# A change to a kernel

A Trainium2 kernel in raw Bass. Each change is traced through the code before it is run; then its result is given, and at the end why.

## The inputs

The reference program's inputs, by name, type and shape:

~~~text
L0_attn_representations: float32 [2, 1024, 128]
L0_attn_Wc: float32 [1280, 128]
L0_attn_bc: float32 [1280]
L0_attn_Wo: float32 [128, 1024]
L0_attn_bo: float32 [128]
L0_ffn_Wg: float32 [8, 128]
L0_ffn_W1: float32 [8, 256, 128]
L0_ffn_W2: float32 [8, 256, 128]
L0_ffn_W3: float32 [8, 128, 256]
L1_attn_a_params: float32 [64]
L1_attn_B_w: float32 [128, 128]
L1_attn_C_w: float32 [128, 128]
L1_attn_D: float32 [128]
L1_ffn_gate_w: float32 [8, 128]
L1_ffn_expert_bias: float32 [8]
L1_ffn_w1: float32 [8, 128, 352]
L1_ffn_w2: float32 [8, 352, 128]
L1_ffn_w3: float32 [8, 128, 352]
L2_attn_Wqkv: float32 [384, 128]
L2_attn_Wproj: float32 [128, 128]
L2_attn_bproj: float32 [128]
L2_ffn_tile_sigs: float32 [8, 32]
L2_ffn_W: float32 [8, 128, 128]
L2_ffn_b: float32 [8, 128]
L3_attn_weight_q: float32 [128, 128]
L3_attn_weight_k: float32 [128, 128]
L3_attn_weight_v: float32 [128, 128]
L3_attn_theta: float32 [128]
L3_ffn_Wg: float32 [128, 8]
L3_ffn_bg: float32 [8]
L3_ffn_W1: float32 [8, 128, 512]
L3_ffn_b1: float32 [8, 512]
L3_ffn_W2: float32 [8, 512, 128]
L3_ffn_b2: float32 [8, 128]
~~~

## The kernel

This version passes the check below. Parts that the changes do not touch are left out, as marked.

~~~python
from contextlib import ExitStack
import numpy as np
import concourse.bass as bass
from concourse import mybir
ALU = mybir.AluOpType
ACT = mybir.ActivationFunctionType
AX = mybir.AxisListType
F32 = mybir.dt.float32
BF16 = mybir.dt.bfloat16
U32 = mybir.dt.uint32
T = 2048
NT = T // 128
NC = 4
CW = 512
NE = 8
EPS = 1e-5
# ... lines 17 to 29 stand in the diff
                  ("wg3", 8), ("th", 1), ("asc", 1), ("dcol", 1), ("bp", 1), ("eb", 8), ("bg", 8),
# ... lines 31 to 41 left out
EARLY = (1, 2, 4, 6, 8, 9)
SCHED = [(g, pr, hf, kt) for g in range(NQ) for pr in range(2) for hf in range(2) for kt in range(8)]
# ... lines 44 to 50 stand in the diff
NG = len(GROUPS)
COPIES = [1 if layer == 3 else 2 for layer, _ in GROUPS]
NTG = [(n * 1024 + NE * (TILE - 1)) // TILE for n in COPIES]
FIRST = [sum(NTG[:q]) for q in range(NG + 1)]
# ... lines 55 to 59 left out
LANES_A = [
# ... lines 61 to 67 left out
    [(78, "gather", 0)],
# ... lines 69 to 75 stand in the diff
    [(71, "end2", 0), (0, "ln", 3, 0)],
# ... lines 77 to 106 left out
    def then_inc(self, *_):
        return self
# ... lines 109 to 111 left out
    def wait_ge(self, sem, value):
        if self.e is not None and self.past.get(id(sem), 0) < value:
            self.e.wait_ge(sem, value)
            self.past[id(sem)] = value
    def mm(self, o, l, r, start=True, stop=True):
        return self.e.matmul(o, l, r, start=start, stop=stop) if self.e else Nothing()
    def tr(self, o, i, idn):
        return self.e.transpose(o, i, idn) if self.e else Nothing()
    def tt(self, o, a, b, op):
        return self.e.tensor_tensor(o, a, b, op) if self.e else Nothing()
    def ts(self, o, a, s0, s1, op0, op1=None):
        if not self.e:
            return Nothing()
        return self.e.tensor_scalar(o, a, s0, None, op0) if op1 is None else self.e.tensor_scalar(o, a, s0, s1, op0, op1)
    def stt(self, o, a, s, b, op0, op1):
        return self.e.scalar_tensor_tensor(out=o, in0=a, scalar=s, in1=b, op0=op0, op1=op1) if self.e else Nothing()
    def red(self, o, a, op, negate=False):
        if not self.e:
            return Nothing()
        return self.e.tensor_reduce(o, a, AX.X, op, negate=True) if negate else self.e.tensor_reduce(o, a, AX.X, op)
    def cp(self, o, a):
        return self.e.tensor_copy(o, a) if self.e else Nothing()
    def rec(self, o, a):
        return self.e.reciprocal(o, a) if self.e else Nothing()
# ... lines 136 to 139 left out
    def scan(self, o, a, b, init, op0, op1):
        return self.e.tensor_tensor_scan(o, a, b, init, op0, op1) if self.e else Nothing()
    def memset(self, o, v):
        return self.e.memset(o, v) if self.e else Nothing()
    def acp(self, o, a):
        return self.e.copy(o, a) if self.e else Nothing()
    def af(self, o, a, fn, **kw):
        return self.e.activation(o, a, fn, **kw) if self.e else Nothing()
    def dma(self, o, i):
        return self.e.dma_start(o, i) if self.e else Nothing()
# ... lines 150 to 160 left out
        e8 = nc.values_load(index, engines=[mybir.EngineType.SP], min_val=0, max_val=NE - 1,
                            skip_runtime_bounds_check_because="the number is held to the last expert where it is made")
# ... lines 163 to 165 left out
        self.new, self.sems, self.place, self.bank = sem, {}, {}, {}
# ... lines 167 to 176 left out
    def up(self, *keys, by=1):
        name = keys[0][0]
        self.n[name] = self.n.get(name, 0) + by
        self.named(name, self.n[name], [k for k in keys if len(k) > 1])
        return self.sem(name), by
    def landed(self, *keys):
        return self.up(*keys, by=16)
    def at(self, *key):
        name, n = self.place.get(key, ("none", 0))
        return self.sem(name), n
    def last(self, name):
        return self.sem(name), self.n.get(name, 0)
    def take(self, ring):
        i = self.turn.get(ring, 0)
        self.turn[ring] = i + 1
        return ring[i % len(ring)]
    def vacant(self, b):
        return self.sem(f"bank{b}_empty"), self.n.get(f"bank{b}_full", 0)
    def filled(self, b, *keys):
        name = f"bank{b}_full"
        self.n[name] = self.n.get(name, 0) + 1
        self.named(name, self.n[name], keys)
        for k in keys:
            self.bank[k] = b
        return self.sem(name), 1
    def emptied(self, key, *keys):
        name, n = self.place[key]
        self.named(name.replace("full", "empty"), n, keys)
        return self.sem(name.replace("full", "empty")), 1
# ... lines 206 to 216 left out
        for _ in range(n if isinstance(n, int) else n[args[0]]):
# ... lines 218 to 232 left out
def _program(nc, A, out, ctx):
# ... lines 234 to 238 left out
    up, landed, at, last = marks.up, marks.landed, marks.at, marks.last
    take, vacant, filled, emptied, bank = marks.take, marks.vacant, marks.filled, marks.emptied, marks.bank
    ps = ctx.enter_context(nc.psum_tensor("ps", [128, 8, CW], F32))
    cf = sb("cf", [128, CF_KEPT])
    cb = sb("cb", [128, CB_N], BF16)
    xs = sb("xs", [128, NT, 128])
    xnT = sb("xnT", [128, T])
    gT = sb("gT", [128, T])
# ... lines 247 to 249 left out
    def C(name):
        o, n = CF_COLS[name]
# ... lines 252 to 258 stand in the diff
    def v3(ap, k):
        return ap.rearrange("p (t k) -> p t k", k=k)
    def bc8(ap):
        return ap.unsqueeze(2).to_broadcast([128, ap.shape[1], 8])
    SM = [0]
    def sm(n):
# ... lines 265 to 270 left out
    gs, g1, g3, oh1, oh2 = (sm(128) for _ in range(5))
    spread0 = sm(64).bitcast(BF16)
    r1, r2, r3, mn_, mt_ = sm(16), sm(16), sm(16), sm(32), sm(32)
# ... lines 274 to 290 left out
    psum_sb = sb("psum_sb", [128, 2048])
# ... lines 292 to 298 left out
    wA = sb("wA", [128, 1280 + 1024])
# ... lines 300 to 303 left out
    bv, bvr = psum_sb[:, 0:1024], psum_sb[:, 1024:2048]
# ... lines 305 to 308 left out
    xsort = [nc.dram_tensor(f"xsort{h}", [NTG[0] * TILE, 128], F32).ap() for h in range(2)]
    ysort = [nc.dram_tensor(f"ysort{h}", [NTG[0] * TILE, 128], F32).ap() for h in range(2)]
    rt = sb("rt", [128, 768])
# ... lines 312 to 315 left out
    pr1 = [area(20400 + 2048 * k, 2048) for k in range(2)]
    pr2 = [area(24496 + 2048 * k, 2048) for k in range(2)]
    pe_sb = pr2[0][0:32, 0:1024]
    qkv = [area(28592 + 384 * k, 384) for k in range(2)]
    sc2 = [area(29360 + 256 * k, 256) for k in range(2)]
    st2 = [area(29872 + 64 * k, 64) for k in range(2)]
    gTT2 = osb_[:, 0:512].bitcast(BF16)
# ... lines 323 to 338 left out
    def M(name):
        o_, n_ = MISC_COLS[name]
        return wA[:, o_:o_ + n_]
    def lnbuf(layer, c):
# ... lines 343 to 352 stand in the diff
    gate3 = [rt[:, 681 + 8 * h:689 + 8 * h] for h in range(2)]
    gap0 = [rt[:, 697 + 8 * h:705 + 8 * h] for h in range(2)]
# ... lines 355 to 372 left out
    def buf(name, J):
        ring = (early if J < FIRST[2] else late)[name]
        return ring[J % len(ring)]
    def weights(J):
        return w_early[J % NW0] if J < FIRST[2] else w_late[(J - FIRST[2]) % NW]
    def w_in(J):
        return f"wa_in{J % NW0}" if J < FIRST[2] else f"w_in{(J - FIRST[2]) % NW}"
    def cols(c):
        return slice(CW * c, CW * c + CW)
# ... lines 382 to 385 left out
    def xtiles(c):
        return xs[:, 4 * c:4 * c + 4, :]
# ... lines 388 to 392 left out
        g, pr, hf, _ = SCHED[8 * u]
        return g, hf, pr, 1024 * (g // 4) + 512 * hf
    def searched(i):
        done = min(i + sum(j < i for j in EARLY), 16 * (NBL - 1))
# ... lines 397 to 402 left out
    def feed_forward(moe, groups):
        slot = 0
        for q in groups:
            while slot < START[q]:
                slot += 1
                yield
# ... lines 409 to 416 stand in the diff
        return [every[i:i + n] for i in range(0, len(every), n)]
    def tensor_program(pe):
        ring = [(5, 6, 7)]
        def ln(layer, c):
            for _ in range(2):
                yield
            buf = lnbuf(layer, c)
            b = take(ring[0])
            pe.wait_ge(*vacant(b))
# ... lines 426 to 589 left out
        def tables():
            for k, (l, r) in enumerate(((M("bw"), C("ft")), (M("bw"), C("jft")), (C("fi"), M("cw")),
                                        (C("fij"), M("cw")))):
# ... lines 593 to 598 stand in the diff
            pe.wait_ge(*vacant(b))
            pe.mm(ps[:, b, 0:1], C("sm")[0:64, :], M("asc")[0:64, :]).then_inc(*filled(b, ("omega", 0)))
        def rec(c):
            x_ = xnT[:, cols(c)]
            pe.wait_ge(*at("xn", 1, c))
            pe.wait_ge(*at("mat_sb", 3))
            for k, w_ in enumerate((wt, wjt)):
                b = take(ring[0])
                pe.wait_ge(*vacant(b))
                pe.mm(ps[:, b, :], w_, x_).then_inc(*filled(b, ("bu", c, k)))
                yield
            yield
            yield
            b = take(ring[0])
            pe.wait_ge(*vacant(b))
            pe.wait_ge(*at("rec_dve", c, "states"))
            pe.mm(ps[:, b, :], gt_, bb_[c % 2], stop=False)
            pe.mm(ps[:, b, :], gjt, bj_[c % 2], start=False).then_inc(*filled(b, ("y1", c)))
        def position():
# ... lines 618 to 624 left out
            ins.then_inc(*filled(b, ("pscore", 0)))
            yield
            split_transposes(8, 0, ("pos",))
        def ffn2(c):
# ... lines 629 to 639 stand in the diff
                if e8 >= 1:
                    p = e8 - 1
# ... lines 642 to 650 left out
            ins.then_inc(*filled(5, ("ffn", 2, c)))
        def tile(i):
            k = i % 2
# ... lines 654 to 660 stand in the diff
            pe.wait_ge(*vacant(b))
            pe.wait_ge(*at(f"tile{k}_pool", i, "out"))
            pe.tr(ps[:, b, 0:128], ot2[k], ident).then_inc(*filled(b, ("tileT", i)))
# ... lines 664 to 701 left out
        def route(q):
            layer, h = GROUPS[q]
            n = 8 * COPIES[q]
            b = take(ring[0])
            pe.wait_ge(*vacant(b))
            pe.wait_ge(*(at("wg0_in", 0) if layer == 0 else at("misc_in", 0)))
            pe.wait_ge(*at("xn", layer, 2 * h))
            pe.wait_ge(*at("xn", layer, 2 * h + 1))
            for j in range(8):
                i0 = 1024 * h + 128 * j
# ... lines 712 to 726 stand in the diff
                b = take(ring[0])
                pe.wait_ge(*vacant(b))
                pe.wait_ge(*at(f"xsort_in{J % 3}", J))
                x_ = buf("xin", J)
# ... lines 731 to 741 left out
            def up(J, part):
                b = 2 * part if layer == 1 else 2 * (J % 2) + part
                pe.wait_ge(*vacant(b))
                pe.wait_ge(*at("xT_sb", J))
                pe.wait_ge(*at(w_in(J), J))
                for f in range(3 if layer == 1 else 2):
                    o = 384 * part + 128 * f if layer == 1 else 256 * part + 128 * f
                    ins = pe.mm(ps[:, b + f // 2, TILE * (f % 2):TILE * (f % 2) + TILE], weights(J)[:, o:o + 128],
                                buf("xT", J))
                ins.then_inc(*filled(b, ("hidden_ps", J, part)))
            def down(J):
                n, o = ((2, 512), (3, 768), None, (4, 512))[layer]
                pe.wait_ge(*vacant(4))
                pe.wait_ge(*at("hid_act" if layer == 3 else "hid_dve", J))
                for f in range(n):
                    ins = pe.mm(ps[:, 4, 0:TILE], weights(J)[:, o + 128 * f:o + 128 * f + 128],
                                buf("hid", J)[:, TILE * f:TILE * f + TILE], start=f == 0, stop=f == n - 1)
                ins.then_inc(*filled(4, ("yT", J)))
            J0 = FIRST[q]
            x_turned(J0)
            for j in range(nt + 1):
                if j >= 2:
# ... lines 764 to 772 left out
                yield
            y_turned(J0 + nt - 1)
            yield
        def feed():
            ring[0] = (6, 7)
            yield from feed_forward(moe, range(2, NG))
        stages = {"ln": ln, "qk": qk, "v": v, "max0": max0, "tail0": tail0,
                  "end0": end0, "end1": end1, "end2": end2, "tables": tables, "rec": rec, "position": position,
                  "ffn2": ffn2, "tile": tile, "att3": att3, "end3": end3, "route": route}
# ... lines 782 to 784 left out
    def vector_program(dve):
        def ln(layer, c):
# ... lines 787 to 955 left out
            dve.tt(xtiles(c), xtiles(c), v3(ps[:, bank["delta", layer, c], :], 128), ALU.add).then_inc(
                *emptied(("delta", layer, c), ("x", layer + 1, c)))
        def end0(c):
# ... lines 959 to 963 left out
            if not under_attention(1, c):
                dve.wait_ge(*at(t, c, "leaky"))
                dve.tt(a, a, xnT[:, cols(c)], ALU.add).then_inc(*up((t,), ("end0", c, "joined")))
# ... lines 967 to 983 stand in the diff
            dve.wait_ge(*at("proj2", c))
            dve.wait_ge(*at("ffn_act", 2, c))
            if c > 0:
                dve.wait_ge(*at("delta", 2, c - 1))
# ... lines 988 to 1111 left out
        def tile(i):
            k = i % 2
            t = f"tile{k}_dve"
            s, mx, ls = sc2[k], st2[k][:, 0:16], st2[k][:, 16:32]
# ... lines 1116 to 1124 stand in the diff
            dve.wait_ge(*at(t, i, "scores"))
            dve.red(mx, s3_, ALU.max, negate=True).then_inc(*up((t, i, "max")))
# ... lines 1127 to 1143 left out
        def att3(c):
# ... lines 1145 to 1158 left out
            for jb in range(nb):
# ... lines 1160 to 1167 left out
                dve.tt(scb[jb % 4][:, i0:512], ps[:, bank["sc3", c, jb], i0:512], dt_sb[:, d0:d0 + 512 - i0],
# ... lines 1169 to 1262 stand in the diff
                n = 512 if layer == 0 else 768
                dve.wait_ge(*at("silu", J))
                dve.wait_ge(*at("hidden_ps", J, 1))
                if J >= 2:
                    dve.wait_ge(*at("yT", J - 2))
                dve.tt(buf("hid", J)[:, 0:n], buf("sil", J)[:, 0:n], two_banks(bank["hidden_ps", J, 1], n),
                       ALU.mult).then_inc(*emptied(("hidden_ps", J, 1), ("hid_dve", J)))
            def y_out(J):
                dve.wait_ge(*at("yT", J))
                if J >= 2:
                    dve.wait_ge(*at("yrow", J - 2))
                dve.cp(buf("yT", J), ps[:, 4, 0:TILE]).then_inc(*emptied(("yT", J), ("yT_sb", J)))
            def rows(J):
                dve.wait_ge(*at("yrow", J))
                if J >= 2:
                    dve.wait_ge(*at(f"ysort_out{J % 2}", J - 2))
                src = ps[:, bank["yrow", J], 0:TILE]
# ... lines 1280 to 1326 left out
    def scalar_program(act):
# ... lines 1328 to 1429 left out
        def tile(i):
            k, c = i % 2, i // 4
# ... lines 1432 to 1438 stand in the diff
            act.af(sc2[k], sc2[k], ACT.Exp, scale=0.125).then_inc(*up(("tile_act", i, "exp")))
            for _ in range(3):
# ... lines 1441 to 1450 left out
        def att3(c):
# ... lines 1452 to 1463 left out
            act.wait_ge(*(at("x", 2, 2 + c) if c < 2 else at("delta", 3, c - 2)))
# ... lines 1465 to 1488 stand in the diff
                    else:
                        act.wait_ge(*at("recip_in1", 31))
                        act.wait_ge(*at("sum", 31))
                    act.af(scaled1[h][:, 1024 * k + 128 * i:1024 * k + 128 * i + 128],
                           lnbuf(1, 2 * h + i // 4)[:, 128 * (i % 4):128 * (i % 4) + 128], ACT.Copy,
                           scale=gate1[h][:, 8 * k + i:8 * k + i + 1]).then_inc(*up(("scaled_rows", q, k, i)))
                yield
        def moe(q):
            layer, nt, J0 = GROUPS[q][0], NTG[q], FIRST[q]
# ... lines 1498 to 1534 left out
        def gather(q):
            layer, h = GROUPS[q]
            for k in range(2):
# ... lines 1538 to 1545 left out
                elif layer == 1:
                    act.wait_ge(*at("rows_sum", 1, c))
                    act.af(gT[:, cols(c)], gT[:, cols(c)], ACT.Silu).then_inc(*up(("gather_act",), ("ffn_rows", 1, c)))
                else:
# ... lines 1550 to 1556 stand in the diff
        def feed():
            yield from feed_forward(moe, range(2, NG))
# ... lines 1559 to 1568 left out
    def pool_program(pool):
# ... lines 1570 to 1649 left out
        def end0(c):
# ... lines 1651 to 1655 left out
            pool.tt(a, a, xnT[:, cols(c)], ALU.add).then_inc(*up(("end0_pool",), ("end0", c, "joined")))
        def tile(i):
            k = i % 2
            t = f"tile{k}_pool"
# ... lines 1660 to 1677 stand in the diff
            pool.tt(s3_, s3_, mx.unsqueeze(2).to_broadcast([128, 16, 16]), ALU.add).then_inc(*up((t, i, "shifted")))
# ... lines 1679 to 1685 left out
            yield
# ... lines 1687 to 1697 stand in the diff
                for J in range(FIRST[q - 1] - 3, FIRST[q - 1]):
                    pool.wait_ge(*at(f"xsort_in{J % 3}", J))
            parts = scatters(q)
            for part in parts:
                for k, i in part:
                    if layer == 1:
                        pool.wait_ge(*at("scaled_rows", q, k, i))
                        src = scaled1[h][:, 1024 * k + 128 * i:1024 * k + 128 * i + 128]
                    else:
                        pool.wait_ge(*at("xnT", layer, 2 * h + i // 4))
                        src = lnbuf(layer, 2 * h + i // 4)[:, 128 * (i % 4):128 * (i % 4) + 128]
# ... lines 1709 to 1737 left out
        weave(feed(), LANES_C, {"ln": ln, "tile": tile, "route": route, "gather": gather})
    def sync_program(sp):
        def load_x(c):
# ... lines 1741 to 1750 stand in the diff
                k4 = (2 * (2 * b + 1) + ty) % 4
                sp.wait_ge(*at(f"scr_out{(2 * 2 * b + ty) % 4}", 2 * b, ty))
                sp.wait_ge(*at(f"scr_out{k4}", 2 * b + 1, ty))
# ... lines 1754 to 1784 left out
        def max0():
            stack(0, range(4))
            for _ in range(19):
                yield
# ... lines 1789 to 1805 stand in the diff
        def unit_tail(u, k):
# ... lines 1807 to 1809 left out
            rec = rec_sb[:, 512 * m:512 * m + 512]
# ... lines 1811 to 1869 left out
        def load_rows(J, q):
# ... lines 1871 to 1873 left out
            sp.dma(v3(buf("xin", J), 128), xsort[GROUPS[q][1]][r:r + TILE, :].rearrange("(k p) d -> p k d", p=128)
                   ).then_inc(*landed((f"xsort_in{J % 3}", J)))
# ... lines 1876 to 1882 stand in the diff
            for J in range(FIRST[q], FIRST[q] + 3):
                load_rows(J, q)
        def moe(q):
            nt, J0 = NTG[q], FIRST[q]
# ... lines 1887 to 1935 left out
def constants():
    f = np.zeros((128, CF_N), np.float64)
    def put(name, a):
        o, _ = CF_COLS[name]
# ... lines 1940 to 1946 left out
    J = np.zeros((128, 128))
# ... lines 1948 to 1960 left out
    S = np.concatenate([s, s], 1)
# ... lines 1962 to 1971 left out
    put("seg16", np.tile((np.arange(128) % 16 > 0).astype(np.float64), (128, 1)))
    put("seg8", np.tile((np.arange(64) % 8 > 0).astype(np.float64), (128, 1)))
    put("steps", np.tile(256.0 * np.arange(4), (128, 1)))
    put("tiles", np.tile(1.0 * np.arange(15), (128, 1)))
    put("w8", np.tile(8.0 - np.arange(8), (128, 1)))
    one = 0x3F80
    b = np.zeros((128, CB_N), np.uint16)
# ... lines 1979 to 1987 stand in the diff
        return np.ascontiguousarray(w.reshape(-1, k, w.shape[-1]).transpose(1, 0, 2).reshape(k, -1))
# ... lines 1989 to 2015 left out
             "bg": np.tile(a["L3_ffn_bg"], (128, 1)), "sig": a["L2_ffn_tile_sigs"].T,
# ... lines 2017 to 2036 left out
~~~

## The check

Each version is built for the chip and then run in the instruction-level simulator with its race detector on. The run must end, and the outputs must be finite and agree with the reference within bounds. A version can fail by a data race, a semaphore race, a deadlock, NaN or inf, wrong values, a read of memory that it has not written, or a refusal by the build. The simulator fills memory that was never written with NaN and refuses most reads of bytes that still belong to an earlier tile.

## Change 1, to the kernel above

~~~diff
--- before.py
+++ after.py
@@ -17,13 +17,15 @@
 BIG = -3.0e38
 CF_COLS = {}
 _off = 0
-for _name, _n in (("ident", 128), ("ft", 128), ("jft", 128), ("fi", 128), ("fij", 128), ("sm", 128),
-                  ("w8", 8), ("seg16", 128), ("seg8", 64), ("steps", 4), ("tiles", 15), ("pe", 1024), ("dt", 1024)):
+for _name, _n in (("ident", 128), ("w8", 8), ("seg16", 128), ("seg8", 64), ("steps", 4), ("tiles", 15), ("ft", 128),
+                  ("jft", 128), ("fi", 128), ("fij", 128), ("sm", 128), ("pe", 1024), ("dt", 1024)):
     CF_COLS[_name] = (_off, _n)
     _off += _n
 CF_N = _off
 CF_KEPT = CF_COLS["pe"][0]
-CB_N = 128 + NE * 128 + 256
+CF_EARLY = CF_COLS["ft"][0]
+CB_EARLY = 384
+CB_N = CB_EARLY + NE * 128
 MISC_COLS = {}
 _off = 0
 for _name, _n in (("wqkvp", 512), ("wq", 128), ("wk", 128), ("wv", 128), ("bw", 128), ("cw", 128), ("wg1", 8),
@@ -44,7 +46,7 @@
 NBL = 2 * NQ
 STEPS = {"ln": 3, "qk": 7, "v": 2, "max0": 20, "end0": 3, "tables": 14, "rec": 5,
          "bias": 1, "bias0": 1, "position": 3, "end1": 2, "ffn2": 9, "tile": 6, "end2": 2, "l3start": 2, "att3": (8, 12, 8, 12),
-         "end3": 3, "route": (10, 10, 30, 10, 8, 8), "gather": 2, "first": 1,
+         "end3": 3, "route": (7, 7, 34, 8, 6, 7), "gather": 2, "first": 1,
          "tail0": 4}
 TILE = 256
 GROUPS = ((0, 0), (0, 1), (1, 0), (1, 1), (3, 0), (3, 1))
@@ -69,7 +71,7 @@
 ]
 LANES_B = [
     [(134, "slowly", 2, "end0", 0), (0, "slowly", 2, "ln", 1, 0), (0, "slowly", 2, "end0", 1),
-     (0, "slowly", 2, "ln", 1, 1), (0, "route", 2), (0, "first", 2)],
+     (0, "slowly", 2, "ln", 1, 1), (0, "slowly", 2, "route", 2), (0, "first", 2)],
     [(0, "gather", 1)],
 ]
 LANES_C = [
@@ -252,7 +254,7 @@
         return cf[:, o:o + n]
     ident = C("ident")
     identb = cb[:, 0:128]
-    below, onesb = (cb[:, CB_N - 256 + 128 * i:CB_N - 128 + 128 * i] for i in range(2))
+    below, onesb = (cb[:, 128 + 128 * i:256 + 128 * i] for i in range(2))
     def area(off, n):
         assert off + n <= AR, (off, n)
         return ar[:, off:off + n]
@@ -343,10 +345,9 @@
         if layer == 3:
             return rec_sb[:, 512:1024] if c % 2 == 0 else lrow[:, :]
         return rec_sb[:, 0:512] if layer == 2 else acc_sb[:, CW * c:CW * c + CW]
-    ohs, ins_ = (rt[:, 64 * i:64 * i + 64].bitcast(BF16) for i in range(2))
-    Rs, cmps = rt[:, 128:256], rt[:, 256:288]
-    cs, cums, bases, ejs, sls = rt[:, 288:296], rt[:, 296:304], rt[:, 304:312], rt[:, 312:327], rt[:, 327:343]
-    cmts = rt[:, 343:463]
+    ohs = rt[:, 0:64].bitcast(BF16)
+    Rs = rt[:, 128:256]
+    cums, bases = rt[:, 296:304], rt[:, 304:312]
     experts = [rt[:, 463 + 15 * q:478 + 15 * q].bitcast(U32) for q in range(NG)]
     slots = [rt[:, 553 + 16 * q:569 + 16 * q].bitcast(U32) for q in range(NG)]
     gate1 = [rt[:, 649 + 16 * h:665 + 16 * h] for h in range(2)]
@@ -409,8 +410,8 @@
             for _ in moe(q):
                 slot += 1
                 yield
-    def spread(q, n):
-        return range(n if q == 2 else 0)
+    def choice_steps(q):
+        return (2, 2, 14, 3, 1, 2)[q]
     def scatters(q):
         every = [(k, i) for k in range(COPIES[q]) for i in range(8)]
         n = 1 if q == 2 else 4
@@ -593,6 +594,7 @@
                 b = take(ring[0])
                 pe.wait_ge(*vacant(b))
                 pe.wait_ge(*at("misc_in", 0))
+                pe.wait_ge(*at("const2_in", 1))
                 pe.mm(ps[:, b, 0:128], l, r).then_inc(*filled(b, ("mat", k)))
                 yield
             b = take(ring[0])
@@ -629,11 +631,12 @@
             x_ = slice(CW * (c % 2), CW * (c % 2) + CW)
             pe.wait_ge(*at("xn", 2, c))
             pe.wait_ge(*at("gT", "pos"))
+            pe.wait_ge(*at("const2_in", 1))
             for e8 in range(NE + 1):
                 if e8 < NE:
                     b = take(ring[0])
                     pe.wait_ge(*vacant(b))
-                    pe.mm(ps[:, b, :], cb[0:24, 128 + 128 * e8:256 + 128 * e8], gTT2[0:24, x_]).then_inc(
+                    pe.mm(ps[:, b, :], cb[0:24, CB_EARLY + 128 * e8:CB_EARLY + 128 + 128 * e8], gTT2[0:24, x_]).then_inc(
                         *filled(b, ("spread", c, e8)))
                 if e8 == 1:
                     pe.wait_ge(*vacant(5))
@@ -654,7 +657,10 @@
             b = take(ring[0])
             pe.wait_ge(*vacant(b))
             pe.wait_ge(*at("xn", 2, i // 4))
-            pe.mm(ps[:, b, 0:384], xnT[:, 128 * i:128 * i + 128], wA[:, 0:384]).then_inc(*filled(b, ("qkv", i)))
+            if i >= 2:
+                pe.wait_ge(*at(f"tile{k}_dve", i - 2, "qk"))
+            pe.mm(ps[:, 4, 256 + 128 * k:384 + 128 * k], xnT[:, 128 * i:128 * i + 128], wA[:, 0:128])
+            pe.mm(ps[:, b, 0:256], xnT[:, 128 * i:128 * i + 128], wA[:, 128:384]).then_inc(*filled(b, ("qkv", i)))
             for _ in range(5):
                 yield
             b = take(ring[0])
@@ -712,15 +718,13 @@
                 ins = pe.mm(ps[:, b, 8 * j:8 * j + 8], xnT[:, i0:i0 + 128],
                             (wg0, M("wg1"), None, M("wg3"))[layer])
             ins.then_inc(*filled(b, ("gscore", q)))
-            for _ in range(4):
-                yield
-            yield from spread(q, 5)
+            for _ in range(choice_steps(q)):
+                yield
             b = take(ring[0])
             pe.wait_ge(*vacant(b))
-            pe.wait_ge(*at("route_dve", q, "counted"))
-            pe.mm(ps[:, b, 0:8 * n], below, ohs[:, 0:8 * n], stop=False)
-            pe.mm(ps[:, b, 0:8 * n], onesb, ins_[:, 0:8 * n], start=False)
-            pe.mm(ps[:, b, 8 * n:8 * n + 8], onesb, ins_[:, n - 1:8 * n:n]).then_inc(*filled(b, ("ranks", q)))
+            pe.wait_ge(*(at("route_dve", q, "chosen") if q != 2 else at("route_pool", q, "chosen")))
+            pe.mm(ps[:, b, 0:8 * n], below, ohs[:, 0:8 * n])
+            pe.mm(ps[:, b, 128:128 + 8 * n], onesb, ohs[:, 0:8 * n]).then_inc(*filled(b, ("ranks", q)))
         def moe(q):
             layer, nt = GROUPS[q][0], NTG[q]
             def x_turned(J):
@@ -967,17 +971,12 @@
             yield
             blend(0, c)
         def blend(layer, c):
-            t = psum_sb[:, 1024 + 512 * (c % 2):1536 + 512 * (c % 2)] if layer else gT[:, cols(c)]
+            t = ps[:, bank["delta", layer, c], :]
             dve.wait_ge(*at("delta", layer, c))
             dve.wait_ge(*at("ffn_rows", layer, c))
-            if layer == 1:
-                dve.wait_ge(*at("sum", 31))
-            if layer == 3 or layer == 1 and c >= 2:
-                dve.wait_ge(*(at("x", layer + 1, c - 2) if c >= 2 else at("x", 2, c + 2)))
-            dve.tt(t, ps[:, bank["delta", layer, c], :], gT[:, cols(c)], ALU.mult).then_inc(
-                *emptied(("delta", layer, c), ("gated", layer, c)))
+            dve.tt(t, t, gT[:, cols(c)], ALU.mult).then_inc(*up(("blend_dve", layer, c), ("gated", layer, c)))
             dve.wait_ge(*at("gated", layer, c))
-            dve.tt(xtiles(c), xtiles(c), v3(t, 128), ALU.add).then_inc(*up(("x_dve",), ("x", layer + 1, c)))
+            dve.tt(xtiles(c), xtiles(c), v3(t, 128), ALU.add).then_inc(*emptied(("delta", layer, c), ("x", layer + 1, c)))
         def end1(c):
             blend(1, c)
         def end2(c):
@@ -1116,9 +1115,18 @@
             s3_ = s.rearrange("p (h g) -> p h g", g=16)
             p1 = pr1[k].rearrange("p (a d) -> p a d", d=8)
             p2 = pr2[k].rearrange("p (a g) -> p a g", g=16)
-            yield
-            yield
-            dve.wait_ge(*at(f"tile{k}_pool", i, "qk"))
+            q4 = ps[:, 4, 256 + 128 * k:384 + 128 * k].rearrange("p (h d) -> p h d", d=8)
+            k4 = qkv[k][:, 128:256].rearrange("p (g d) -> p g d", d=8)
+            yield
+            dve.wait_ge(*at("qkv_sb", i))
+            if i < 2:
+                dve.wait_ge(*at("sorted1", 3))
+            else:
+                dve.wait_ge(*at(t, i - 2, "scores"))
+            dve.tt(pr1[k].rearrange("p (h g d) -> p h g d", h=16, g=16), q4.unsqueeze(2).to_broadcast([128, 16, 16, 8]),
+                   k4.unsqueeze(1).to_broadcast([128, 16, 16, 8]), ALU.mult).then_inc(*up((t, i, "qk")))
+            yield
+            dve.wait_ge(*at(t, i, "qk"))
             if i >= 2:
                 dve.wait_ge(*at(f"tile{k}_pool", i - 2, "av"))
             dve.red(s, p1, ALU.add).then_inc(*up((t, i, "scores")))
@@ -1169,94 +1177,143 @@
                        ALU.mult).then_inc(*emptied(("sc3", c, jb), ("decayed", c, jb)))
         def end3(c):
             blend(3, c)
-        def route(q):
-            layer, h = GROUPS[q]
-            n = 8 * COPIES[q]
-            s, a, g = (v3(x[:, 64 * h:64 * h + 64], 8) for x in (gs, g1, g3))
-            m, q1, m2 = (x[:, 8 * h:8 * h + 8] for x in (r1, r2, r3))
+        def counted(q):
+            n, nt = 8 * COPIES[q], NTG[q]
             t = "route_dve"
-            oh, before, R_ = ohs[:, 0:8 * n], ins_[:, 0:8 * n], Rs[:, 0:8 * n]
             def done(ins, *key):
                 ins.then_inc(*(up((t,), (t, q, *key)) if key else up((t,))))
                 dve.wait_ge(*last(t))
-            def hot(k):
-                return oh.rearrange("p (e v) -> p v e", v=n)[:, 8 * k:8 * k + 8, :]
-            def first(sc, k, m_):
+            def pcol(o, k):
+                return ps[:, bank["ranks", q], o:o + k]
+            def by_expert(ap):
+                return ap.rearrange("p (e v) -> p e v", v=n)
+            oh = ohs[:, 0:8 * n]
+            row, incl = pcol(0, 8 * n), pcol(256, 8 * n)
+            cmp4, cs, cumsp, sls, ejs = pcol(384, 32), pcol(416, 8), pcol(424, 8), pcol(432, n), pcol(448, nt)
+            dve.wait_ge(*at("ranks", q))
+            done(dve.scan(incl, C("seg16" if n == 16 else "seg8"), pcol(128, 8 * n), 0.0, ALU.mult, ALU.add))
+            done(dve.tt(cmp4.rearrange("p (e k) -> p e k", k=4), incl[:, n - 1:8 * n:n].unsqueeze(2).to_broadcast([128, 8, 4]),
+                        C("steps").unsqueeze(1).to_broadcast([128, 8, 4]), ALU.is_gt))
+            done(dve.red(cs, cmp4.rearrange("p (e k) -> p e k", k=4), ALU.add))
+            dve.scan(cums, cs, C("w8"), 0.0, ALU.add, ALU.bypass).then_inc(*up((t,)))
+            done(dve.scan(cumsp, cs, C("w8"), 0.0, ALU.add, ALU.bypass))
+            done(dve.tt(bases, cums, cs, ALU.subtract))
+            done(dve.stt(by_expert(Rs[:, 0:8 * n]), bases.unsqueeze(2).to_broadcast([128, 8, n]), float(TILE),
+                         by_expert(row), ALU.mult, ALU.add))
+            done(dve.tt(row, Rs[:, 0:8 * n], incl, ALU.add))
+            done(dve.tt(row, row, oh, ALU.mult))
+            done(dve.red(sls, row.rearrange("p (e v) -> p v e", v=n), ALU.add))
+            done(dve.cp(slots[q][:, 0:n], sls), "slots")
+            cmt = pcol(128, 8 * nt).rearrange("p (j e) -> p j e", e=8)
+            done(dve.tt(cmt, cumsp.unsqueeze(1).to_broadcast([128, nt, 8]),
+                        C("tiles")[:, 0:nt].unsqueeze(2).to_broadcast([128, nt, 8]), ALU.is_le))
+            done(dve.red(ejs, cmt, ALU.add))
+            dve.ts(experts[q][:, 0:nt], ejs, float(NE - 1), None, ALU.min).then_inc(
+                *emptied(("ranks", q), ("experts", q)))
+        def hot(q, k):
+            n = 8 * COPIES[q]
+            return ohs[:, 0:8 * n].rearrange("p (e v) -> p v e", v=n)[:, 8 * k:8 * k + 8, :]
+        def route(q):
+            if q == 2:
+                return route_beside(q)
+            return route_alone(q)
+        def route_alone(q):
+            layer, h = GROUPS[q]
+            m, q1, m2 = (x[:, 8 * h:8 * h + 8] for x in (r1, r2, r3))
+            t = "route_dve"
+            def done(ins, *key):
+                ins.then_inc(*(up((t,), (t, q, *key)) if key else up((t,))))
+                dve.wait_ge(*last(t))
+            def first(sc, k, m_, *key):
                 done(dve.red(m_, sc, ALU.max))
                 done(dve.tt(g, sc, bc8(m_), ALU.is_equal))
                 done(dve.tt(g, g, C("w8").unsqueeze(1).to_broadcast([128, 8, 8]), ALU.mult))
-                yield from spread(q, 1)
                 done(dve.red(q1, g, ALU.max))
-                done(dve.tt(hot(k), g, bc8(q1), ALU.is_equal))
+                done(dve.tt(hot(q, k), g, bc8(q1), ALU.is_equal), *key)
             dve.wait_ge(*at("gscore", q))
             dve.wait_ge(*(at("const_in", 1) if layer == 0 else at("misc_in", 0)))
+            if q >= 2:
+                dve.wait_ge(*at("experts", q - 1))
             src = v3(ps[:, bank["gscore", q], 0:64], 8)
-            ins = (dve.cp(s, src) if layer < 3 else
-                   dve.tt(s, src, M("bg").unsqueeze(1).to_broadcast([128, 8, 8]), ALU.add))
-            ins.then_inc(*emptied(("gscore", q), ("gscore_sb", q)))
-            dve.wait_ge(*at("gscore_sb", q))
+            if q == 4:
+                s, g = src, v3(ps[:, bank["gscore", q], 64:128], 8)
+                done(dve.tt(s, s, M("bg").unsqueeze(1).to_broadcast([128, 8, 8]), ALU.add))
+            else:
+                s, a, g = (v3(x[:, 64 * h:64 * h + 64], 8) for x in (gs, g1, g3))
+                ins = (dve.cp(s, src) if layer < 3 else
+                       dve.tt(s, src, M("bg").unsqueeze(1).to_broadcast([128, 8, 8]), ALU.add))
+                ins.then_inc(*emptied(("gscore", q), ("gscore_sb", q)))
+                dve.wait_ge(*at("gscore_sb", q))
             if layer == 0:
-                yield from first(s, 0, m)
-                done(dve.stt(a, hot(0), BIG, s, ALU.mult, ALU.add))
-                yield
-                yield from first(a, 1, m2)
+                first(s, 0, m)
+                done(dve.stt(a, hot(q, 0), BIG, s, ALU.mult, ALU.add))
+                yield
+                first(a, 1, m2, "chosen")
                 done(dve.tt(gap0[h], m2, m, ALU.subtract), "gap")
-                yield
-                yield
             else:
                 done(dve.red(m, s, ALU.max, negate=True))
                 done(dve.tt(s, s, bc8(m), ALU.add), "shifted")
-                yield
-                yield
+                if q != 4:
+                    yield
                 dve.wait_ge(*at("route_act", q))
                 done(dve.red(m, s, ALU.add))
                 done(dve.rec(m, m))
                 done(dve.tt(s, s, bc8(m), ALU.mult))
-            if layer == 0:
-                pass
-            elif layer == 1:
-                done(dve.tt(a, s, M("eb").unsqueeze(1).to_broadcast([128, 8, 8]), ALU.add))
-                yield from spread(q, 1)
-                for k in range(2):
-                    yield from first(a, k, m)
-                    if k == 0:
-                        done(dve.stt(a, hot(0), BIG, a, ALU.mult, ALU.add))
-                        yield
-                    done(dve.tt(g, hot(k), s, ALU.mult))
-                    done(dve.red(gate1[h][:, 8 * k:8 * k + 8], g, ALU.add), "gate", k)
-                    yield from spread(q, 1)
-            else:
-                yield
-                yield from first(s, 0, gate3[h])
-            done(dve.scan(before, C("seg16" if n == 16 else "seg8"), oh, 0.0, ALU.mult, ALU.add), "counted")
-            yield
-            dve.wait_ge(*at("ranks", q))
-            b = bank["ranks", q]
-            done(dve.tt(cmps.rearrange("p (e k) -> p e k", k=4),
-                        ps[:, b, 8 * n:8 * n + 8].unsqueeze(2).to_broadcast([128, 8, 4]),
-                        C("steps").unsqueeze(1).to_broadcast([128, 8, 4]), ALU.is_gt))
-            done(dve.red(cs, cmps.rearrange("p (e k) -> p e k", k=4), ALU.add))
-            done(dve.scan(cums, cs, cs, 0.0, ALU.add, ALU.bypass))
-            done(dve.tt(bases, cums, cs, ALU.subtract))
-            dve.stt(R_.rearrange("p (e v) -> p e v", v=n), bases.unsqueeze(2).to_broadcast([128, 8, n]), float(TILE),
-                    ps[:, b, 0:8 * n].rearrange("p (e v) -> p e v", v=n), ALU.mult, ALU.add).then_inc(
-                *emptied(("ranks", q), ("ranks_sb", q)))
-            dve.wait_ge(*at("ranks_sb", q))
-            yield from spread(q, 1)
-            done(dve.tt(R_, R_, oh, ALU.mult))
-            done(dve.red(sls[:, 0:n], R_.rearrange("p (e v) -> p v e", v=n), ALU.add))
-            done(dve.cp(slots[q][:, 0:n], sls[:, 0:n]), "slots")
-            yield from spread(q, 1)
-            nt = NTG[q]
-            cmt = cmts[:, 0:8 * nt].rearrange("p (j e) -> p j e", e=8)
-            done(dve.tt(cmt, cums.unsqueeze(1).to_broadcast([128, nt, 8]),
-                        C("tiles")[:, 0:nt].unsqueeze(2).to_broadcast([128, nt, 8]), ALU.is_le))
-            done(dve.red(ejs[:, 0:nt], cmt, ALU.add))
-            done(dve.ts(experts[q][:, 0:nt], ejs[:, 0:nt], float(NE - 1), None, ALU.min), "experts")
+                if layer == 1:
+                    done(dve.tt(a, s, M("eb").unsqueeze(1).to_broadcast([128, 8, 8]), ALU.add))
+                    for k in range(2):
+                        first(a, k, m, *(("chosen",) if k else ()))
+                        if k == 0:
+                            done(dve.stt(a, hot(q, 0), BIG, a, ALU.mult, ALU.add))
+                        done(dve.tt(g, hot(q, k), s, ALU.mult))
+                        ins = dve.red(gate1[h][:, 8 * k:8 * k + 8], g, ALU.add)
+                        if k == 0:
+                            done(ins, "gate", k)
+                            yield
+                        else:
+                            ins.then_inc(*up((t,), ("gate", q)))
+                else:
+                    first(s, 0, gate3[h], "chosen")
+                    dve.red(q1, g, ALU.max).then_inc(
+                        *(emptied(("gscore", q), ("gate", q)) if q == 4 else up((t,), ("gate", q))))
+            yield
+            counted(q)
             if layer == 0:
                 dve.wait_ge(*at("route_act", q))
                 done(dve.ts(share0[h], gap0[h], 1.0, None, ALU.add))
                 done(dve.rec(share0[h], share0[h]), "share")
+        def route_beside(q):
+            layer, h = GROUPS[q]
+            s, a, g = (v3(x[:, 64 * h:64 * h + 64], 8) for x in (gs, g1, g3))
+            m, q1 = r1[:, 8 * h:8 * h + 8], r2[:, 8 * h:8 * h + 8]
+            t = "route_dve"
+            dve.wait_ge(*at("gscore", q))
+            dve.cp(s, v3(ps[:, bank["gscore", q], 0:64], 8)).then_inc(*emptied(("gscore", q), ("gscore_sb", q)))
+            dve.wait_ge(*at("gscore_sb", q))
+            dve.red(m, s, ALU.max, negate=True).then_inc(*up((t, q, "top")))
+            for _ in range(4):
+                yield
+            dve.wait_ge(*at("route_act", q))
+            dve.red(m, s, ALU.add).then_inc(*up((t, q, "sum")))
+            dve.wait_ge(*at(t, q, "sum"))
+            dve.rec(m, m).then_inc(*up((t, q, "share")))
+            yield
+            yield
+            dve.wait_ge(*at("route_pool", q, "biased"))
+            dve.red(m, a, ALU.max).then_inc(*up((t, q, "max", 0)))
+            for k in range(2):
+                yield
+                yield
+                dve.wait_ge(*at("route_pool", q, "weighed", k))
+                dve.red(q1, g, ALU.max).then_inc(*up((t, q, "which", k)))
+                yield
+                yield
+                dve.wait_ge(*at("route_pool", q, "gated", k))
+                dve.red(gate1[h][:, 8 * k:8 * k + 8], g, ALU.add).then_inc(
+                    *(up((t,), (t, q, "gate", k)) if k == 0 else up((t,), ("gate", q))))
+                if k == 0:
+                    dve.red(m, a, ALU.max).then_inc(*up((t, q, "max", 1)))
+            counted(q)
         def moe(q):
             layer, nt, J0 = GROUPS[q][0], NTG[q], FIRST[q]
             def product(J):
@@ -1432,7 +1489,8 @@
             act.wait_ge(*at("qkv", i))
             if i >= 2:
                 act.wait_ge(*at(f"tile{k}_pool", i - 2, "av"))
-            act.acp(qkv[k], ps[:, bank["qkv", i], 0:384]).then_inc(*emptied(("qkv", i), ("qkv_sb", i)))
+                act.wait_ge(*at(f"tile{k}_dve", i - 2, "qk"))
+            act.acp(qkv[k][:, 128:384], ps[:, bank["qkv", i], 0:256]).then_inc(*emptied(("qkv", i), ("qkv_sb", i)))
             yield
             yield
             act.wait_ge(*at(f"tile{k}_pool", i, "shifted"))
@@ -1465,24 +1523,27 @@
             act.acp(s3b[c % 2], ps[:, 5, :]).then_inc(*emptied(("pv3", c, nb - 1), ("s3", c)))
         def route(q):
             layer, h = GROUPS[q]
-            s = gs[:, 64 * h:64 * h + 64]
-            yield
             if layer == 0:
                 yield
                 yield
                 act.wait_ge(*at("route_dve", q, "gap"))
                 act.af(gap0[h], gap0[h], ACT.Exp).then_inc(*up(("route_act", q)))
                 return
-            act.wait_ge(*at("route_dve", q, "shifted"))
+            for _ in range({2: 3, 4: 0}.get(q, 1)):
+                yield
+            if q != 4:
+                s = gs[:, 64 * h:64 * h + 64]
+            else:
+                s = ps[:, bank["gscore", q], 0:64]
+            act.wait_ge(*at("route_pool" if q == 2 else "route_dve", q, "shifted"))
             act.af(s, s, ACT.Exp).then_inc(*up(("route_act", q)))
             if layer == 3:
                 return
-            for _ in range(4):
-                yield
-            yield from spread(q, 7)
+            for _ in range(14 if q == 2 else 3):
+                yield
             for part in scatters(q):
                 for k, i in part:
-                    act.wait_ge(*at("route_dve", q, "gate", k))
+                    act.wait_ge(*(at("gate", q) if k else at("route_dve", q, "gate", 0)))
                     act.wait_ge(*at("xnT", 1, 2 * h + i // 4))
                     if q == 2:
                         act.wait_ge(*at("pvd", 127))
@@ -1550,7 +1611,7 @@
                     for i in range(4 * k, 4 * k + 4):
                         g = gT[:, 128 * (8 * h + i):128 * (8 * h + i) + 128]
                         act.wait_ge(*at(f"rows_in{i}", q, i))
-                        act.wait_ge(*at("route_dve", q, "counted"))
+                        act.wait_ge(*at("gate", q))
                         ins = act.af(g, g, ACT.Silu, scale=gate3[h][:, i:i + 1])
                         ins.then_inc(*(up(("gather_act",), ("ffn_rows", 3, c)) if i % 4 == 3 else up(("gather_act",))))
                 yield
@@ -1660,18 +1721,11 @@
             q_ = qkv[k]
             mx, ls = st2[k][:, 0:16], st2[k][:, 16:32]
             s3_ = sc2[k].rearrange("p (h g) -> p h g", g=16)
-            q4 = q_[:, 0:128].rearrange("p (h d) -> p h d", d=8).unsqueeze(2).to_broadcast([128, 16, 16, 8])
-            k4 = q_[:, 128:256].rearrange("p (g d) -> p g d", d=8).unsqueeze(1).to_broadcast([128, 16, 16, 8])
             v4 = q_[:, 256:384].rearrange("p (g d) -> p d g", d=8).unsqueeze(1)
             s4 = s3_.unsqueeze(2)
             o4 = pr2[k].rearrange("p (h d g) -> p h d g", h=16, d=8)
-            pool.wait_ge(*at("qkv_sb", i))
-            if i >= 2:
-                pool.wait_ge(*at(f"tile{k}_dve", i - 2, "scores"))
-            else:
+            if i < 2:
                 pool.wait_ge(*at("pscore", 0))
-                pool.wait_ge(*at("sorted1", 3))
-            pool.tt(pr1[k].rearrange("p (h g d) -> p h g d", h=16, g=16), q4, k4, ALU.mult).then_inc(*up((t, i, "qk")))
             yield
             yield
             pool.wait_ge(*at(f"tile{k}_dve", i, "max"))
@@ -1687,11 +1741,52 @@
             pool.wait_ge(*at(f"tile{k}_dve", i, "recip"))
             pool.wait_ge(*at(f"tile{k}_dve", i, "summed"))
             pool.tt(v3(ot2[k], 8), v3(ot2[k], 8), bc8(ls), ALU.mult).then_inc(*up((t, i, "out")))
+        def choices(q):
+            layer, h = GROUPS[q]
+            s, a, g = (v3(x[:, 64 * h:64 * h + 64], 8) for x in (gs, g1, g3))
+            m, q1 = r1[:, 8 * h:8 * h + 8], r2[:, 8 * h:8 * h + 8]
+            n, t = 8 * COPIES[q], "route_pool"
+            def hot(k):
+                return ohs[:, 0:8 * n].rearrange("p (e v) -> p v e", v=n)[:, 8 * k:8 * k + 8, :]
+            def done(ins, *key):
+                ins.then_inc(*(up((t,), (t, q, *key)) if key else up((t,))))
+                pool.wait_ge(*last(t))
+            yield
+            yield
+            pool.wait_ge(*at("route_dve", q, "top"))
+            pool.tt(s, s, bc8(m), ALU.add).then_inc(*up((t, q, "shifted")))
+            for _ in range(3):
+                yield
+            pool.wait_ge(*at("route_dve", q, "share"))
+            done(pool.tt(s, s, bc8(m), ALU.mult))
+            done(pool.tt(a, s, M("eb").unsqueeze(1).to_broadcast([128, 8, 8]), ALU.add), "biased")
+            for k in range(2):
+                yield
+                yield
+                pool.wait_ge(*at("route_dve", q, "max", k))
+                if k:
+                    pool.wait_ge(*at("route_dve", q, "gate", 0))
+                done(pool.tt(g, a, bc8(m), ALU.subtract))
+                done(pool.ts(g, g, 0.0, None, ALU.is_equal))
+                done(pool.tt(g, g, C("w8").unsqueeze(1).to_broadcast([128, 8, 8]), ALU.mult), "weighed", k)
+                yield
+                yield
+                pool.wait_ge(*at("route_dve", q, "which", k))
+                done(pool.tt(g, g, bc8(q1), ALU.subtract))
+                done(pool.ts(hot(k), g, 0.0, None, ALU.is_equal), *(("chosen",) if k else ()))
+                if k == 0:
+                    done(pool.ts(g, hot(0), BIG, None, ALU.mult))
+                    done(pool.tt(a, a, g, ALU.add))
+                done(pool.tt(g, hot(k), s, ALU.mult), "gated", k)
+            for _ in range(4):
+                yield
         def route(q):
             layer, h = GROUPS[q]
-            for _ in range(5):
-                yield
-            yield from spread(q, 7)
+            if q == 2:
+                yield from choices(q)
+            else:
+                for _ in range(choice_steps(q) + 1):
+                    yield
             pool.wait_ge(*at("route_dve", q, "slots"))
             pool.wait_ge(*at(f"clear{h}_in", 0))
             if q >= 2:
@@ -1741,10 +1836,12 @@
             sp.dma(xtiles(c), xv[:, 4 * c:4 * c + 4, :]).then_inc(*landed((f"x_in{c}", 0)))
         def clear(h):
             n = NTG[0] * TILE
-            for r in range(0, n, 1024):
-                k = min(1024, n - r)
-                sp.dma(xsort[h][r:r + k, :], A["x"][0, 0:k, :]).then_inc(
-                    *landed((f"clear{h}_in", 0) if r + k == n else (f"clear{h}_in",)))
+            if h == 0:
+                sp.wait_ge(*at("x_in0", 0))
+            for r in range(0, n, 512):
+                k = min(512, n - r) // 128
+                sp.dma(xsort[h][r:r + 128 * k, :].rearrange("(p t) d -> p t d", p=128), xs[:, 0:k, :]).then_inc(
+                    *landed((f"clear{h}_in", 0) if r + 128 * k == n else (f"clear{h}_in",)))
         def stack(g, heads):
             b, q, s = g // 4, g % 4, g % 3
             for ty in range(2):
@@ -1789,17 +1886,19 @@
             rows_in(0)
         def feed0():
             load_x(0)
-            sp.dma(cf[:, :], A["cf"][:, 0:CF_KEPT]).then_inc(*landed(("const_in",)))
+            sp.dma(cf[:, 0:CF_EARLY], A["cf"][:, 0:CF_EARLY]).then_inc(*landed(("const_in",)))
+            load_x(1)
             sp.dma(wg0, A["L0_Wg"]).then_inc(*landed(("wg0_in", 0)))
-            load_x(1)
-            sp.dma(cb[:, :], A["cb"].bitcast(BF16)).then_inc(*landed(("const_in", 1)))
-            sp.dma(bv, A["L0_bv"].partition_broadcast(128)).then_inc(*landed(("bv_in", 0)))
+            sp.dma(cb[:, 0:CB_EARLY], A["cb"].bitcast(BF16)[:, 0:CB_EARLY]).then_inc(*landed(("const_in", 1)))
             sp.dma(bias_qk[:, :], A["L0_bqk"]).then_inc(*landed(("wa0_in",)))
             sp.dma(wA[:, 0:1280], A["L0_WcT"]).then_inc(*landed(("wa0_in", 0)))
+            sp.dma(bv[0:96, :], A["L0_bv"].partition_broadcast(96)).then_inc(*landed(("bv_in", 0)))
             load_x(2)
+            load_x(3)
             clear(0)
-            load_x(3)
             clear(1)
+            sp.dma(cf[:, CF_EARLY:CF_KEPT], A["cf"][:, CF_EARLY:CF_KEPT]).then_inc(*landed(("const2_in",)))
+            sp.dma(cb[0:24, CB_EARLY:CB_N], A["cb"].bitcast(BF16)[0:24, CB_EARLY:CB_N]).then_inc(*landed(("const2_in", 1)))
             sp.dma(bo[:, :], A["L0_bo"]).then_inc(*landed(("wb0_in",)))
             sp.dma(wA[:, 1280:2304], A["L0_WoT"]).then_inc(*landed(("wb0_in", 0)))
             yield from feed_forward(moe, range(2))
@@ -1876,7 +1975,7 @@
         def ahead(q):
             return 5 if GROUPS[q][0] == 0 else 3
         def first(q):
-            sp.wait_ge(*at("route_dve", q, "experts"))
+            sp.wait_ge(*at("experts", q))
             for J in range(FIRST[q], FIRST[q] + ahead(q)):
                 load_w(J, q)
             sp.wait_ge(*at(f"sorted{GROUPS[q][1]}", q))
@@ -1979,9 +2078,9 @@
     b[:, 0:128] = one * np.eye(128, dtype=np.uint16)
     for e in range(NE):
         for r in range(3):
-            b[8 * r + e, 128 + 128 * e:256 + 128 * e] = one
-    b[:, CB_N - 256:CB_N - 128] = 0xBF80 * (np.arange(128)[:, None] >= np.arange(128)[None, :])
-    b[:, CB_N - 128:] = one
+            b[8 * r + e, CB_EARLY + 128 * e:CB_EARLY + 128 + 128 * e] = one
+    b[:, 128:256] = 0xBF80 * (np.arange(128)[:, None] >= np.arange(128)[None, :])
+    b[:, 256:384] = one
     return f.astype(np.float32), b
 def layouts(a):
     def blocks(w, k):
~~~

### Trace

1. The diff, hunk by hunk.
 - Constants: `cf` is reordered into early and late parts. `cb` becomes 384 early columns plus 1024 spread columns.
 - STEPS and LANES_B: route lengths change, and route 2 goes "slowly".
 - `below`/`onesb` move to cb 128:384. The rt views `ins_`, `cmps`, `cs`, `ejs`, `sls` and `cmts` go.
 - `spread` becomes `choice_steps`.
 - PE tables and ffn2: new waits on `const2_in`.
 - PE tile: q goes to `ps[:, 4, 256+128k : 384+128k]`, k and v to `ps[:, b, 0:256]`.
 - PE route: ranks are made from `ohs` only, in columns 0 and 128.
 - DVE blend: in place in the delta bank.
 - DVE tile: takes the q·k product from Pool, reading bank 4.
 - DVE route: `counted`, `route_alone`, `route_beside`, with scratch in the ranks bank.
 - ACT: the tile copy shrinks, route waits change, and gather waits on `gate`.
 - Pool: tile loses the product, and `choices` is added for q=2.
 - SP: `clear` reads `xs`, the loads are split, and `bv` fills 96 partitions.

2. Constants. `const_in` receives 16 from `cf[:, 0:CF_EARLY]` and 16 from cb's first 384 columns. The name `("const_in", 1)` stands at 32, so one wait covers both. Early cf holds ident, w8, seg16, seg8, steps and tiles, of which all but ident are read by `counted`. `ft` to `fij` and `sm` are read in `tables`, after `pe.wait_ge(*at("const2_in", 1))`, also at 32. The spread matrices are read as `cb[0:24, CB_EARLY + ...]`, and exactly those 24 rows are loaded. This is consistent.

3. `bv[0:96, :]`: are partitions 96 to 127 read? The readers of `bv` are left out, so that cannot be settled here.

4. Clear: NTG[0] = (2048+2040)//256 = 15, so 3840 rows. There are seven trips of 512 (k=4) and one of 256 (k=2). `xs[:, 0:4, :]` is what `load_x(0)` fills, and `sp.wait_ge(*at("x_in0", 0))` precedes. Can DVE write xtiles(0) while clear(1) still reads it? The blend waits on `ffn_rows` 0,0, made from gathered rows. Pool waits on `clear1_in` in route(1), and the lane holds gather 0 at slot 78. The start of route 1 is in left-out lines, so this is likely ordered but not proved.

5. Rank arithmetic. The old R was below·oh plus ones·inclusive scan. `row` is now −(count of k ≥ m) and columns 128 on are totals per column; the scan with `seg16` restarts at every expert, so `incl` is the same inclusive sum. `incl[:, n-1:8n:n]` gives the eight totals. Then bases·256 + row + incl, masked by oh, gives the old slot. Both matmuls start in one bank. The second clears only the written bits, not the data, as the Trainium skill's PSUM page states, and neither accumulates. Equal values.

6. Layout for n=16, nt=15: row 0:128, totals 128:256, incl 256:384, cmp4 384:416, cs 416:424, cumsp 424:432, sls 432:448, ejs 448:463. cmt takes 128:248 after its totals are consumed. Everything fits in 512.

7. Does any VectorE instruction take two PSUM tensors? The skill's PSUM page says the second would read as zeros. `tt(bases, cums, cs)` has cums in SBUF. `stt` takes bases from SBUF and row from PSUM. `tt(row, Rs, incl)` has one. `scan(cumsp, cs, C("w8"))` has one, and bypass keeps the first. For q=4, s and g are in PSUM but meet only M("bg"), m, gate3, w8 and q1, all SBUF. Blend pairs the bank with gT, then with xs. The tile product pairs bank 4 with qkv. All legal.

8. Route 2 on Pool. DVE incs "top", Pool waits on it, shifts s and incs "shifted"; ACT takes Exp; DVE sums after `route_act` and incs "share". Pool makes a and incs "biased", and DVE writes m after it. With k=0: max 0, weighed, which, gated, gate 0, max 1. With k=1, Pool waits on both max 1 and gate 0 before writing g. PE waits on `at("route_pool", q, "chosen")`. Pool touches no PSUM there. No cycle, no unordered reuse.

9. `ohs` reuse: q=3 waits on `experts` 2, and that needed ranks 2. For q=2, Pool's first hot write follows "top", issued by DVE after counted(1) in the same stream, where the read of oh was waited for. Closed, given that stream order.

10. Tile buffers in SBUF. ACT's copy to `qkv[k][:, 128:384]` waits on `tile{k}_pool` av and `tile{k}_dve` qk of i−2. DVE's write of pr1[k] waits on "scores" of i−2, or on `sorted1` 3 for i<2, and Pool reaches that through "max". The removed Pool product took its waits with it to DVE. Sound by bytes.

11. Bank 4. Trip i=0: PE writes columns 256:384, then incs `qkv` 0 through bank b. ACT copies and incs `qkv_sb` 0; DVE then reads `q4` from bank 4. Trip i=1: PE's guard is `vacant(b)`, `xn` and nothing else, as `if i >= 2` is false; it writes 384:512 of bank 4. Does anything order that after DVE's read for tile 0? Its `vacant(b)` covers a ring bank, not bank 4. Trip i=2 waits on tile 0's qk, but not on tile 1's, whose q4 read may be running. Trip 15 waits on 13's qk, not 14's. So PE writes bank 4 unordered against a DVE read of the same bank and partitions.

12. Is bank 4 shared further? `down(J)` waits on `vacant(4)` and writes `ps[:, 4, 0:TILE]`, columns 0:256. The tile product neither takes nor empties bank 4: no `filled(4, ...)`, no `emptied`. Pool's weave lists both `feed()` and `tile`, so expert tiles and attention tiles interleave. `down` can therefore run under the q4 read. Byte ranges 0:256 and 256:512 are disjoint, so values survive a byte-only view. The skill's PSUM page says two engines in one bank × quadrant collide whatever columns they touch, and that guarding must be by bank. Accumulation in `down` itself is not broken, because no yield stands between its matmuls.

13. The in-place blend holds the delta bank until the second `tt`, whose `emptied` releases it; both are DVE, with `gated` between. In route, ACT's Exp on the gscore bank for q=4 stands between DVE's "shifted" and `route_act`. Both keep the bank rule, which bank 4 alone breaks.

14. Weighing: arithmetic, operand rules and semaphore chains hold in the printed lines. The fault found is step 11's and 12's: PE writes to bank 4 and DVE q4 reads of it that no wait orders. Its bytes never overlap, so a check by bytes alone would let it through; that and the unseen `bv` readers are the uncertainty. The forecast is a PSUM bank conflict, reported as a data race.

Verdict before the run: it fails with a data race (chance of passing: 48 in 100).

### Result

The version failed with a data race.

~~~text
PsumBankConflict: PSUM bank conflict (core 0): DVE READ(ps) and the earlier PE WRITE(ps) both use PSUM bank 4, partitions 0-31, and nothing orders them: the earlier instruction is PE instruction #2591 and engine DVE is only synchronized with PE instructions through #2590.
Prior Instruction I-3892 :  PE Matmult wait:S[bank7_empty]>=113 out=[dt.float32@ps_set+2304:[[4096, 128], [1, 128]]] in=[dt.float32@wA_set:[[2304, 128], [1, 128]], dt.float32@xnT_set:[[2048, 128], [1, 128]]] start_tensor_calc=True stop_tensor_calc=True tile_size=(128, 128) tile_position=(0, 0) 
Current Instruction I-7354 : DVE TensorCopy wait:S[bank4_full]>=226 out=[dt.float32@ar_set+18608:[[30720, 128], [1, 256]]] in=[dt.float32@ps_set+2048:[[4096, 128], [1, 256]]]  update:S[bank4_empty]++1
~~~

## Trying a fix

The DVE `TensorCopy` reads `ps_set+2048`, 256 columns, after `bank4_full>=226`: this is `dve.cp(buf("yT", J), ps[:, 4, 0:TILE])` in `y_out`. The prior PE write starts at 2304 = 4·512 + 256, the `k = 0` query matmul, whose printed wait is for `bank7_empty`. DVE is ordered with PE only through #2590, and this write is #2591. Steps 11 and 12 found bank 4 unguarded; the message shows `y_out` as the colliding reader, beside their `q4` read. The change set it off with `pe.mm(ps[:, 4, 256 + 128 * k:...])`. A repair must keep queries out of bank 4. Claiming bank 4 would couple tiles to `down` and `y_out`, with a likely cycle. The already claimed ring bank has room for all 384 columns, and ACT can copy them before releasing it.

~~~diff
--- before.py
+++ after.py
@@ -658,8 +658,5 @@
             pe.wait_ge(*vacant(b))
             pe.wait_ge(*at("xn", 2, i // 4))
-            if i >= 2:
-                pe.wait_ge(*at(f"tile{k}_dve", i - 2, "qk"))
-            pe.mm(ps[:, 4, 256 + 128 * k:384 + 128 * k], xnT[:, 128 * i:128 * i + 128], wA[:, 0:128])
-            pe.mm(ps[:, b, 0:256], xnT[:, 128 * i:128 * i + 128], wA[:, 128:384]).then_inc(*filled(b, ("qkv", i)))
+            pe.mm(ps[:, b, 0:384], xnT[:, 128 * i:128 * i + 128], wA[:, 0:384]).then_inc(*filled(b, ("qkv", i)))
             for _ in range(5):
                 yield
@@ -1116,5 +1113,5 @@
             p1 = pr1[k].rearrange("p (a d) -> p a d", d=8)
             p2 = pr2[k].rearrange("p (a g) -> p a g", g=16)
-            q4 = ps[:, 4, 256 + 128 * k:384 + 128 * k].rearrange("p (h d) -> p h d", d=8)
+            q4 = qkv[k][:, 0:128].rearrange("p (h d) -> p h d", d=8)
             k4 = qkv[k][:, 128:256].rearrange("p (g d) -> p g d", d=8)
             yield
@@ -1491,5 +1488,5 @@
                 act.wait_ge(*at(f"tile{k}_pool", i - 2, "av"))
                 act.wait_ge(*at(f"tile{k}_dve", i - 2, "qk"))
-            act.acp(qkv[k][:, 128:384], ps[:, bank["qkv", i], 0:256]).then_inc(*emptied(("qkv", i), ("qkv_sb", i)))
+            act.acp(qkv[k], ps[:, bank["qkv", i], 0:384]).then_inc(*emptied(("qkv", i), ("qkv_sb", i)))
             yield
             yield
~~~

Bank 4 is then used only by its claimed users among the printed lines, and the ring bank passes from PE to ACT and back through its own pair of semaphores. DVE reads all queries after `qkv_sb`, and ACT overwrites them only after `qk` of tile i−2. The product stays on DVE and no wait is added. What may remain is a fault hidden so far: the bank held through the q=4 route, the `bv` rows, or `clear(1)` reading `xs`. Chance of passing: 80 in 100.

The patched version passed the check.

The run confirms that the bank conflict is gone and that none of the feared faults was reported; the patched version was not run on a chip. The patch cures the fault: queries return to ring bank b, under its own vacancy and release. The product stays on DVE. Given up are the query read straight from PSUM and ACT's smaller copy, 384 columns again instead of 256. No printed place needs the same mend. The forecast before the run said that a repair must keep queries out of bank 4; that is too strict, since any waits that order the query write and its read against `down` and `y_out` would also do, and the cycle feared there was not shown.

## Why change 1 failed

The rule that decides the case is in the message, and the Trainium skill's PSUM page has it too: two engines in one bank × quadrant collide even at disjoint columns. The query matmul never waited for `vacant(4)`. Overlap in time on a chip would raise `PSUM_COLLISION` and could spoil the read, so the fault is real on a chip too (not run). Before the change, q, k and v shared ring bank b, under `vacant(b)` and `filled(b, ...)`.

The trace in hindsight. The forecast was right. Step 12 decided it: "The tile product neither takes nor empties bank 4". The message names another read than steps 11, 12 and 14 chose: the copy in `y_out`, against the q write, which the trace never listed as a pair.

Step 11's pair, a q write under the previous tile's q4 read, was not reported. Whether it was open rests on lanes left out, since tile 0's later PE wait for `"out"` would order tile 1 if it came first. Step 11's conclusion that the write is unordered was therefore not proved. Step 10 is wrong in a detail: not all waits of the removed product went to DVE, for the wait on `pscore` stays on Pool. The patched version has neither that pair nor `down` under the q4 read, because DVE now reads q from SBUF.

The 15 tiles and the column layout of steps 4 and 6 recount correctly. The result settles that the checker works by bank. The pass of the patched version means that step 3's `bv` doubt led to no reported fault; its readers are still unprinted.

To carry over. When a matmul output moves into a PSUM bank that another stage already uses, check that the new write and its read are ordered against every access by another engine to that bank in the same 32-partition quadrants, by the bank's vacancy and release or by other waits, even where the columns are disjoint.
